# A change to a kernel

A Trainium2 kernel in raw Bass. Each change is traced through the code before it is run; then its result is given, and at the end why.

## The inputs

From the reference program:

~~~python
kernel_name = 'mk_seq_preln_d2_jaxref_r4_a28b4e'
~~~

The reference program's inputs, by name, type and shape:

~~~text
L0_attn_x: float32 [8, 512, 256]
L0_attn_Wqkv: float32 [768, 256]
L0_attn_bqkv: float32 [768]
L0_attn_Wproj: float32 [256, 256]
L0_attn_bproj: float32 [256]
L0_ffn_gate_w: float32 [256, 8]
L0_ffn_w1: float32 [8, 256, 1024]
L0_ffn_b1: float32 [8, 1024]
L0_ffn_w2: float32 [8, 1024, 256]
L0_ffn_b2: float32 [8, 256]
L1_attn_W_Q: float32 [16, 256, 1]
L1_attn_W_K: float32 [16, 256, 1]
L1_attn_W_V: float32 [16, 256, 64]
L1_attn_W_O: float32 [256, 64, 16]
L1_attn_ln1_w: float32 [256]
L1_attn_ln1_b: float32 [256]
L1_attn_ln2_w: float32 [256]
L1_attn_ln2_b: float32 [256]
L1_attn_W1: float32 [256, 1024]
L1_attn_b1: float32 [1024]
L1_attn_W2: float32 [1024, 256]
L1_attn_b2: float32 [256]
L1_ffn_router_w: float32 [256, 64]
L1_ffn_router_b: float32 [64]
L1_ffn_w1: float32 [64, 256, 64]
L1_ffn_b1: float32 [64, 64]
L1_ffn_w2: float32 [64, 64, 256]
L1_ffn_b2: float32 [64, 256]
L1_ffn_sw1: float32 [2, 256, 512]
L1_ffn_sb1: float32 [2, 512]
L1_ffn_sw2: float32 [2, 512, 256]
L1_ffn_sb2: float32 [2, 256]
~~~

## The kernel

This version passes the check below. Parts that the changes do not touch are left out, as marked.

~~~python
from contextlib import ExitStack
import numpy as np
import concourse.bass as bass
from concourse import mybir
F32 = mybir.dt.float32
F32R = mybir.dt.float32r
BF16 = mybir.dt.bfloat16
I32 = mybir.dt.int32
U32 = mybir.dt.uint32
ALU = mybir.AluOpType
ACT = mybir.ActivationFunctionType
AX = mybir.AxisListType
P = 128
B, S, D = 8, 512, 256
TOKENS = B * S
NT = TOKENS // P
TB = S // P
KC = D // P
# ... lines 19 to 25 left out
        self.sem = ctx.enter_context(nc.semaphore(name))
        self.name, self.per_turn, self.base, self.n = name, per_turn, base, 0
    def tick(self, amount=1):
        self.n += amount
        return amount
    def at(self, count, turn=None):
        return (0 if turn is None else turn * self.per_turn) + (self.base + count)
    def close(self):
        assert self.per_turn in (0, self.n), (self.name, self.n)
# ... lines 35 to 50 left out
def attention0_phase(nc, g, t):
    W3 = 3 * D
    with ExitStack() as ctx:
# ... lines 54 to 57 left out
        def sig(name, per_turn=0):
            return Signal(ctx, nc, "a0_" + name, per_turn)
# ... lines 60 to 65 left out
        HALF = P // 2
# ... lines 67 to 128 left out
        xT_done, xT_hi, xT_lo = sig("xT_done", KC), sig("xT_hi", KC), sig("xT_lo", KC)
# ... lines 130 to 177 left out
        def _(sp):
# ... lines 179 to 189 left out
            for j in range(2):
                rows = slice(j * HALF, (j + 1) * HALF)
                for u in range(2):
                    cut = slice(u * HALF, (u + 1) * HALF)
# ... lines 194 to 225 left out
        def _(dve):
# ... lines 227 to 265 left out
            def low_parts(s, k):
                for c in range(KC):
                    dve.wait_ge(xT_hi.sem, xT_hi.at(c + 1, s))
                    dve.tensor_tensor(xnT_lo[:, c, :], ring[k][:, c * S:(c + 1) * S], xnT_hi[:, c, :],
                                      ALU.subtract).then_inc(xT_lo.sem, xT_lo.tick())
            def biased(s, m, n, k):
                dve.wait_ge(qkv_done.sem, qkv_done.at(n + 1, s))
                dve.tensor_tensor(qk[:, n].rearrange("p q h d -> p (q h d)"), ring[k][:, 0:2 * D],
                                  bias_qkv[:, 0:2 * D],
                                  ALU.add).then_inc(qkv_taken.sem, qkv_taken.tick())
                dve.tensor_tensor(v_heads[m][:, n, :, 0:DH0], ring[k][:, 2 * D:W3].rearrange("p (h d) -> p h d", h=H0),
                                  bias_qkv[:, 2 * D:W3].rearrange("p (h d) -> p h d",
                                                                  h=H0), ALU.add).then_inc(qkv_taken.sem, qkv_taken.tick())
            def prepare():
# ... lines 280 to 283 left out
                free = att[:, :, :, :].rearrange("p (a q) h d -> p a q h d", a=2)
# ... lines 285 to 288 left out
            def low_att(s, k):
                for c in range(KC):
                    dve.wait_ge(attT_hi.sem, attT_hi.at(c + 1, s))
                    dve.tensor_tensor(xnT_lo[:, c, :], ring[k][:, c * S:(c + 1) * S], xnT_hi[:, c, :],
                                      ALU.subtract).then_inc(attT_lo.sem, attT_lo.tick())
            def add_proj(s, k):
                dve.wait_ge(bias_added.sem, bias_added.at(TB, s))
                for n in range(TB):
                    dve.wait_ge(proj_done.sem, proj_done.at(n // 2 * 2 + 2, s))
                    dve.tensor_tensor(g.x[:, s * TB + n, :], g.x[:, s * TB + n, :], tokens(k, n), ALU.add).then_inc(proj_added.sem,
                            proj_added.tick())
            def body(s, m, before, more):
                if more:
                    norm(s + 1)
                for what, r in ORDER:
# ... lines 304 to 318 left out
                    if what == "a2":
# ... lines 320 to 324 left out
                        dve.scalar_tensor_tensor(out=at[:, :, :, 1], in0=top[r % 2][:, :, :], scalar=-1.0,
                                                 in1=at[:, :, :,
                                                        0], op0=ALU.mult, op1=ALU.subtract).then_inc(max_ready.sem, max_ready.tick())
# ... lines 328 to 344 left out
        def _(act):
            def high_parts(s, k):
                for c in range(KC):
                    act.wait_ge(xT_done.sem, xT_done.at(c + 1, s))
                    act.activation(xnT_hi[:, c, :], ring[k][:, c * S:(c + 1) * S], ACT.Copy).then_inc(xT_hi.sem, xT_hi.tick())
# ... lines 350 to 380 left out
        def _(pe):
            def split_product(out, pairs):
                ops = [(l[a], r_[b]) for l, r_ in pairs for a, b in ((0, 0), (0, 1), (1, 0))]
# ... lines 384 to 393 left out
            def project(s, n, k):
                if n == 0:
                    pe.wait_ge(xT_lo.sem, xT_lo.at(KC, s))
# ... lines 397 to 414 left out
            def prepare():
                pe.wait_ge(w_split.sem, w_split.at(SPLITS))
                transpose_tokens(0, 0)
                for n in range(TB):
                    if n == 2:
                        pe.wait_ge(xT_lo.sem, xT_lo.at(KC, 0))
# ... lines 421 to 424 left out
            def wait_taken(what, r, s):
# ... lines 426 to 431 left out
                if what == "x":
                    pe.wait_ge(xT_lo.sem, xT_lo.at(KC, s + 1))
# ... lines 434 to 443 left out
            def body(s, m, before, more):
                pe.wait_ge(stacked.sem, stacked.at(2 * TB, s))
                absent = (() if before else ("t", "y")) + (() if more else ("x", "p"))
                for what, r in ORDER:
# ... lines 448 to 485 left out
                    elif what in ("a0", "a1", "a2"):
                        pe.wait_ge(evac.sem, evac.at(r + 1, s))
                        for tb, at in A_TILES[int(what[1])]:
                            diag = at + tb * P
                            for j in range(2):
                                rows = slice(j * HALF, (j + 1) * HALF)
                                pe.matmul(banks(k)[:, j, at:at + (tb + 1) * P], kq_T[rows, q_at(r), tb * P:(tb + 1) * P],
                                          kq_T[rows, k_at(r), 0:(tb + 1) * P], start=True, stop=False)
                            for u, cut in ((0, slice(0, P)), (1, slice(HALF, P))):
                                for j in range(2):
                                    rows = slice(j * HALF, (j + 1) * HALF)
                                    last = pe.matmul(banks(k)[:, j, diag + cut.start:diag + cut.stop], half_eye[rows, u, :],
                                                     mask_ts[rows, u, cut], start=False, stop=(u == 1))
                        last.then_inc(scores.sem, scores.tick())
                    elif what in ("b0", "b1", "b2"):
                        if what == "b0":
                            pe.wait_ge(max_evac.sem, max_evac.at(r + 1, s))
                        for sblk, at in B_TILES[int(what[1])]:
                            for j in range(2):
                                rows = slice(j * HALF, (j + 1) * HALF)
                                pe.matmul(banks(k)[:, j, at:at + S - sblk * P], kq_T[rows, k_at(r), sblk * P:(sblk + 1) * P],
                                          qT_max[r % 2][rows, sblk * P:S], start=True, stop=False)
                            for u, cut in ((0, slice(0, HALF)), (1, slice(0, P))):
                                for j in range(2):
                                    rows = slice(j * HALF, (j + 1) * HALF)
                                    last = pe.matmul(banks(k)[:, j, at + cut.start:at + cut.stop], half_eye[rows, u, :],
                                                     mask_st[rows, u, cut], start=False, stop=(u == 1))
                        last.then_inc(shifted.sem, shifted.tick())
                    elif what in ("v0", "v1", "v2", "v3"):
                        group, sblk = r // 2, int(what[1])
                        if sblk == 0:
# ... lines 517 to 519 left out
                            elif before:
# ... lines 521 to 525 left out
                                             probs[pair % 3][:, j, PROBS_AT[sblk]:PROBS_AT[sblk] + S - sblk * P],
                                             start=(sblk == 0), stop=(sblk == TB - 1))
                        if sblk == TB - 1:
                            last.then_inc(heads_done.sem, heads_done.tick())
                    elif what == "o":
                        pe.wait_ge(heads_out.sem, heads_out.at(r // 2 + 1, s))
                        for n in range(TB):
                            last = pe.transpose(pT[:, n * P:(n + 1) * P], heads_T[:, n * P:(n + 1) * P], g.ident[:, :])
                        last.then_inc(heads_turned.sem, heads_turned.tick())
            def finish():
                pe.wait_ge(probs_ready.sem, probs_ready.at(3 * PAIRS, B - 1))
                transpose_att(B - 1, 0)
                project_att(B - 1, 1)
            turns(pe, prepare, body, finish)
E0, F0 = 8, 1024
# ... lines 541 to 547 stand in the diff
    with ExitStack() as ctx:
        def sb(name, shape, dt=F32):
            return ctx.enter_context(nc.sbuf_tensor("r0_" + name, shape, dt))
        def sig(name, per_turn=0, base=0):
            return Signal(ctx, nc, "r0_" + name, per_turn, base)
        gate_raw = sb("gate_raw", [P, KC, E0])
        gate_hi, gate_lo = sb("gate_hi", [P, KC, E0], F32R), sb("gate_lo", [P, KC, E0], F32R)
        tri_raw, tri, ones = sb("tri_raw", [P, P]), sb("tri", [P, P], BF16), sb("ones", [P, P], BF16)
        expert_ids, slot_ids = sb("expert_ids", [P, NT, E0]), sb("slot_ids", [1, MAPPED, E0])
        stats, mv = sb("stats", [P, NT, 6]), sb("mv", [P, NT, 2])
        var, rstd, newton, half, three_halves = (sb(n_, [P, NT]) for n_ in ("var", "rstd", "newton", "half", "three_halves"))
        yT_hi, yT_lo = ([sb(f"yT_{part}{q}", [P, KC, S], F32R) for q in range(2)] for part in ("hi", "lo"))
        y_now = [sb(f"y_now{q}", [P, TB, D]) for q in range(2)]
        masked = sb("masked", [P, NT, E0])
        y_kept = sig("y_kept", 2, 2)
        logits = sb("logits", [P, NT, E0])
        A, C = sb("A", [P, NT, E0]), sb("C", [P, NT, E0])
        pick = [sb(f"pick{k}", [P, NT, E0]) for k in range(2)]
        best = [sb(f"best{k}", [P, NT]) for k in range(2)]
        first = sb("first", [P, NT])
        both = [sb(f"both{k}", [P, NT, E0], BF16) for k in range(3)]
        rank = sb("rank", [P, NT, E0])
        count, slots, slots_i = sb("count", [P, E0]), sb("slots", [P, E0]), sb("slots_i", [P, E0], I32)
        upto, base, one8 = sb("upto", [P, E0]), sb("base", [P, E0]), sb("one8", [P, E0])
# ... lines 572 to 578 left out
        y_ready, transposed, hi_ready, lo_ready = sig("y_ready", 2 * TB), sig("transposed", 2 * KC), sig("hi_ready",
# ... lines 580 to 615 left out
        def _(dve):
# ... lines 617 to 626 left out
            dve.tensor_scalar(var[:, :], mv[:, :, 1], EPS, None, ALU.add).then_inc(stat_step.sem, stat_step.tick())
# ... lines 628 to 636 left out
            dve.tensor_tensor(gate_lo[:, :, :], gate_raw[:, :, :], gate_hi[:, :, :], ALU.subtract).then_inc(split.sem,
# ... lines 638 to 640 left out
            with dve.Fori(0, B // 2) as i:
                for q in range(2):
                    dve.wait_ge(y_kept.sem, y_kept.at(q - 1, i))
                    for n in range(TB):
                        at = (i * 2 + q) * TB + n
                        dve.tensor_scalar(y_now[q][:, n, :], g.x[:, at, :], mv[:, bass.ds(at, 1), 0], rstd[:, bass.ds(at, 1)],
                                          ALU.subtract, ALU.mult).then_inc(y_ready.sem, y_ready.tick())
                for q in range(2):
                    for c in range(KC):
                        dve.wait_ge(hi_ready.sem, hi_ready.at(q * KC + c + 1, i))
                        dve.tensor_tensor(yT_lo[q][:, c, :], yT_ps[q][:, c * S:(c + 1) * S], yT_hi[q][:, c, :],
                                          ALU.subtract).then_inc(lo_ready.sem, lo_ready.tick())
# ... lines 653 to 660 left out
            for k in range(2):
# ... lines 662 to 666 left out
                dve.scalar_tensor_tensor(out=C[:, :, :], in0=expert_ids[:, :, :], scalar=float(-E0), in1=A[:, :, :],
                                         op0=ALU.add, op1=ALU.mult).then_inc(route_step.sem, route_step.tick())
# ... lines 669 to 671 left out
                dve.tensor_scalar(first[:, :], first[:, :], float(E0), None, ALU.add).then_inc(route_step.sem,
# ... lines 673 to 677 left out
                if k == 0:
                    dve.tensor_scalar(A[:, :, :], pick[0][:, :, :], -2.0 * HUGE, HUGE, ALU.mult,
                                      ALU.add).then_inc(route_step.sem, route_step.tick())
# ... lines 681 to 685 left out
            dve.tensor_tensor(first[:, :], best[1][:, :], best[0][:, :], ALU.subtract).then_inc(exp_step.sem, exp_step.tick())
            dve.wait_ge(exp_step.sem, exp_step.at(exp_step.n))
            dve.tensor_tensor(both[0][:, :, :], pick[0][:, :, :], pick[1][:, :, :], ALU.add).then_inc(route_step.sem,
# ... lines 689 to 691 left out
            while hop < NT:
                dst = both[1 + k % 2]
                dve.tensor_copy(dst[:, 0:hop, :], src[:, 0:hop, :]).then_inc(route_step.sem, route_step.tick())
                dve.tensor_tensor(dst[:, hop:NT, :], src[:, hop:NT, :], src[:, 0:NT - hop, :],
                                  ALU.add).then_inc(route_step.sem, route_step.tick())
# ... lines 697 to 705 left out
            dve.tensor_copy(count[:, :], count_ps[:, 0:E0]).then_inc(route_step.sem, route_step.tick())
            dve.wait_ge(route_step.sem, route_step.at(route_step.n))
            dve.tensor_scalar(slots_i[:, :], count[:, :], float(SLOT_TOKENS - 1), None, ALU.add).then_inc(route_step.sem,
# ... lines 709 to 715 left out
            dve.tensor_tensor_scan(upto[:, :], one8[:, :], slots[:, :], 0.0, ALU.mult, ALU.add).then_inc(route_step.sem,
                    route_step.tick())
            dve.wait_ge(route_step.sem, route_step.at(route_step.n))
            dve.tensor_tensor(base[:, :], upto[:, :], slots[:, :], ALU.subtract).then_inc(route_step.sem, route_step.tick())
            dve.wait_ge(route_step.sem, route_step.at(route_step.n))
            dve.tensor_scalar(base[:, :], base[:, :], float(SLOT_TOKENS), None, ALU.mult).then_inc(route_step.sem,
                    route_step.tick())
            dve.wait_ge(route_step.sem, route_step.at(route_step.n))
            dve.tensor_tensor(rank[:, :, :], rank[:, :, :], base[:, :].unsqueeze(1).broadcast_to([P, NT, E0]),
                              ALU.add).then_inc(route_step.sem, route_step.tick())
            dve.wait_ge(route_step.sem, route_step.at(route_step.n))
            for k in range(2):
# ... lines 728 to 730 left out
                dve.tensor_reduce(row_f[:, :], A[:, :, :], AX.X, ALU.add).then_inc(route_step.sem, route_step.tick())
# ... lines 732 to 738 left out
            dve.tensor_reduce(over[:, :], o[:, :, :], AX.X, ALU.add).then_inc(route_step.sem, route_step.tick())
            dve.wait_ge(route_step.sem, route_step.at(route_step.n))
            dve.tensor_scalar(over[:, :], over[:, :], float(E0 - 1), None, ALU.min).then_inc(route_step.sem, route_step.tick())
# ... lines 742 to 745 left out
            dve.tensor_scalar(first[:, :], g.share[1][:, :], 1.0, None, ALU.add).then_inc(route_step.sem, route_step.tick())
# ... lines 747 to 753 left out
        def _(act):
            with act.Fori(0, B // 2) as i:
# ... lines 756 to 760 left out
                for q in range(2):
                    act.wait_ge(y_ready.sem, y_ready.at((q + 1) * TB, i))
                    act.activation(g.y[:, bass.ds((i * 2 + q) * TB, TB), :], y_now[q][:, :, :],
# ... lines 764 to 767 left out
        def _(pe):
            pe.wait_ge(split.sem, split.at(5))
            with pe.Fori(0, B // 2) as i:
                for q in range(2):
                    pe.wait_ge(y_ready.sem, y_ready.at((q + 1) * TB, i))
# ... lines 773 to 777 left out
                for q in range(2):
                    pe.wait_ge(lo_ready.sem, lo_ready.at((q + 1) * KC, i))
                    for n in range(TB):
                        cols = slice(n * P, (n + 1) * P)
                        ops = [(a[:, c, cols], b_[:, c, :]) for c in range(KC)
                               for a, b_ in ((yT_hi[q], gate_hi), (yT_hi[q], gate_lo), (yT_lo[q], gate_hi))]
                        for m, (l, r_) in enumerate(ops):
                            last = pe.matmul(lg_ps[q][:, n * E0:(n + 1) * E0], l, r_, start=(m == 0), stop=(m == len(ops) - 1))
                    last.then_inc(logits_done.sem, logits_done.tick())
            pe.wait_ge(picked.sem, picked.at(1))
            pe.matmul(rank_ps[:, 0:NT * E0], tri[:, :], both[0][:, :, :].rearrange("p n e -> p (n e)"), start=True, stop=False)
            total = g.total
            pe.matmul(rank_ps[:, E0:NT * E0], ones[:, :], total[:, 0:NT - 1, :].rearrange("p n e -> p (n e)"), start=False,
                      stop=True)
            pe.matmul(count_ps[:, 0:E0], ones[:, :], total[:, NT - 1, :], start=True, stop=True).then_inc(ranked.sem,
                    ranked.tick())
def experts0_phase(nc, g, t):
    with ExitStack() as ctx:
        def sb(name, shape, dt=F32):
            return ctx.enter_context(nc.sbuf_tensor("e0_" + name, shape, dt))
        def sig(name, per_turn=0, base=0):
            return Signal(ctx, nc, "e0_" + name, per_turn, base)
        w1, w2 = sb("w1", [P, KC, F0]), sb("w2", [P, FC0, D])
        w1_parts = [[sb(f"w1_{part}{k}", [P, KC, F0], F32R) for part in ("hi", "lo")] for k in range(2)]
        w2_parts = [[sb(f"w2_{part}{k}", [P, FC0, D], F32R) for part in ("hi", "lo")] for k in range(2)]
        b1, b2 = [sb(f"b1_{k}", [P, FC0]) for k in range(2)], [sb(f"b2_{k}", [P, D]) for k in range(2)]
        xs = [sb(f"xs{k}", [P, ST, D]) for k in range(2)]
        xT_hi, xT_lo = (sb(f"xT_{part}", [P, KC, SLOT_TOKENS], F32R) for part in ("hi", "lo"))
        h = sb("h", [P, FC0, SLOT_TOKENS])
        h_parts = [sb(f"h_{part}", [P, FC0, SLOT_TOKENS], F32R) for part in ("hi", "lo")]
        ys = [sb(f"ys{k}", [P, ST, D]) for k in range(2)]
        x_ps = ctx.enter_context(nc.psum_tensor("e0_x_ps", [P, KC * SLOT_TOKENS], F32))
# ... lines 810 to 820 stand in the diff
        h_hi, h_lo = sig("h_hi", 2 * BANKS, BANKS), sig("h_lo", 2 * BANKS, BANKS)
        y_done, y_ready = sig("y_done", 2, 1), sig("y_ready", 2 * ST, ST)
        stored = [sig(f"stored{k}", 16, 16) for k in range(2)]
        block = ctx.enter_context(nc.Block())
        rows_in = t["sorted_x"].rearrange("(s n p) d -> s p n d", p=P, n=ST)
# ... lines 826 to 837 stand in the diff
            sp.dma_start(w2[:, :, :], t["w2_0"][bass.ds(e, 1)].rearrange("o (c p) d -> p (o c) d",
                                                                         p=P)).then_inc(w2_loaded.sem, 16)
        def transpose_x(pe, kn):
            for c in range(KC):
                for n in range(ST):
                    at = c * SLOT_TOKENS + n * P
                    last = pe.transpose(x_ps[:, at:at + P], xs[kn][:, n, c * P:(c + 1) * P], g.ident[:, :])
            last.then_inc(x_transposed.sem, 1)
        flat = lambda ap: ap.rearrange("p c t -> p (c t)")
        @block.sync
        def _(sp):
            load(sp, 0, 0, lambda what: None)
# ... lines 850 to 862 stand in the diff
        def _(pool):
            for k in range(2):
                pool.dma_start(t["sorted_y"][SLOTS * SLOT_TOKENS + k * P:SLOTS * SLOT_TOKENS + (k + 1) * P, :],
                               g.x[:, 0, :]).then_inc(stored[k].sem, stored[k].base)
# ... lines 867 to 884 stand in the diff
                dve.memset(g.scratch[:, k:k + 1], 0.0).then_inc(sem.sem, sem.base)
            dve.memset(g.scratch[:, 8:9], 0.0).then_inc(x_transposed.sem, 1)
# ... lines 887 to 987 stand in the diff
F1 = 1024
FC1 = F1 // P
COS_EPS = 1e-6
def attention1_phase(nc, g, t):
    with ExitStack() as ctx:
        def sb(name, shape, dt=F32):
            return ctx.enter_context(nc.sbuf_tensor("a1_" + name, shape, dt))
        def ps(name):
            return ctx.enter_context(nc.psum_tensor("a1_" + name, [P, S], F32))
        def sig(name, per_turn=0, base=0):
            return Signal(ctx, nc, "a1_" + name, per_turn, base)
        QUAD = 32
        ROWS = QUAD + H1
        parts = lambda name, shape: [sb(f"{name}_{part}", shape, F32R) for part in ("hi", "lo")]
        wqk, wv, wo = parts("wqk", [P, KC, 2, ROWS]), parts("wv", [P, KC, HD1]), parts("wo", [P, HC, D])
        w1, w2 = parts("w1", [P, KC, F1]), parts("w2", [P, FC1, D])
        scale1, shift1, scale2, shift2 = (sb(n_, [P, KC]) for n_ in ("scale1", "shift1", "scale2", "shift2"))
        b1 = sb("b1", [P, FC1])
# ... lines 1006 to 1029 left out
        hidden = [running_hidden[:, 2 + m, :] for m in range(2)]
# ... lines 1031 to 1033 left out
        v_ps, run_ps, h_ps = [ps("v0_ps"), ps("v1_ps")], ps("run_ps"), ps("h_ps")
# ... lines 1035 to 1113 left out
        def _(pool):
# ... lines 1115 to 1128 left out
            def residual(s):
                for n in range(TB):
                    pool.wait_ge(mixed_ready.sem, mixed_ready.at(n + 1, s))
                    pool.tensor_tensor(g.x[:, s * TB + n, :], g.x[:, s * TB + n, :], mixed[:, n, :],
                                       ALU.add).then_inc(x_plus.sem, x_plus.tick())
            for n in range(STAGES):
                s, c, done, u = n // HC, n % HC, n - 1, n - BACK
                if 0 <= u < CHUNKS:
                    pool.wait_ge(hid_hi.sem, hid_hi.at(u + 1))
                    pool.tensor_tensor(hidden_parts[:, u % 2, 1, :], hidden[u % 2][:, :], hidden_parts[:, u % 2, 0, :],
                                       ALU.subtract).then_inc(hid_lo.sem, hid_lo.tick())
                if c == 2 and live(s - 1):
                    residual(s - 1)
                if 0 <= done < CHUNKS:
# ... lines 1143 to 1145 left out
                    pool.tensor_tensor(heads[done % 2][:, :], weighted[:, done % 2, 0, :], weighted[:, done % 2, 1, :],
                                       ALU.add).then_inc(heads_ready.sem, heads_ready.tick())
                    pool.wait_ge(heads_hi.sem, heads_hi.at(done + 1))
                    pool.tensor_tensor(head_parts[:, done % 2, 1, :], heads[done % 2][:, :], head_parts[:, done % 2, 0, :],
                                       ALU.subtract).then_inc(heads_lo.sem, heads_lo.tick())
# ... lines 1151 to 1153 left out
        def _(dve):
# ... lines 1155 to 1165 left out
            def low_weights(pieces):
                for m in pieces:
                    _, _, c, n = BIG[m]
                    dve.wait_ge(piece_hi.sem, piece_hi.at(m + 1))
                    dve.tensor_tensor(part_of(m, 1), raw(m, c, n), part_of(m, 0), ALU.subtract).then_inc(split.sem, split.tick())
            PIECES_AT = {8: (0, 1), 14: (2,), 20: (3,), 26: (4,)}
            for n in range(NT):
                dve.wait_ge(gathered[n % RING].sem, gathered[n % RING].at(32 * (n // RING + 1)))
                for k in range(2):
                    dve.scalar_tensor_tensor(out=g.x[:, n, :], in0=got(n, k), scalar=g.share[k][:, n:n + 1],
                                             in1=g.x[:, n, :], op0=ALU.mult, op1=ALU.add).then_inc(combined.sem, combined.tick())
# ... lines 1177 to 1184 left out
            dve.tensor_scalar(var[:, 0, :], mv[:, :, 1], EPS, None, ALU.add).then_inc(stat_step.sem, stat_step.tick())
            dve.tensor_scalar(var[:, 1, :], mv[:, :, 1], 1.0 + EPS, EPS * EPS, ALU.mult, ALU.add).then_inc(stat_step.sem, stat_step.tick())
# ... lines 1187 to 1193 left out
            for k in range(2):
                dve.tensor_tensor(b2_rows[QUAD:QUAD + 1, k, :], b2_raw[:, :], b2_rows[0:1, 0, :],
                                  ALU.subtract).then_inc(stat_step.sem, stat_step.tick())
# ... lines 1197 to 1203 left out
            def front(s, m, at):
                if at == "norm":
                    for n in range(TB):
                        dve.tensor_scalar(zf[:, n, :], g.x[:, s * TB + n, :], mv[:, bass.ds(s * TB + n, 1), 0],
                                          token(twice, s, n),
                                          ALU.subtract, ALU.mult).then_inc(znF.sem, znF.tick())
                if at in ("low0", "low1"):
                    c = int(at[3])
                    dve.wait_ge(yF_hi.sem, yF_hi.at(c + 1, s))
                    dve.tensor_tensor(front_T[m][1][:, c, :], yT[:, c, :], front_T[m][0][:, c, :],
                                      ALU.subtract).then_inc(yF_lo.sem, yF_lo.tick())
                if at == "keys":
                    dve.wait_ge(trig_ready.sem, trig_ready.at(1, s))
                    dve.tensor_tensor_scan(run[0:ROWS, :], ones[0:ROWS, :].broadcast_to([ROWS, S]), trig[:, 1, :], 0.0,
                                           ALU.mult, ALU.add).then_inc(front_step.sem, front_step.tick())
# ... lines 1219 to 1226 left out
            def back(s, at):
                if at == "mix":
                    back_step.n = seeded2.n = 0
                    dve.wait_ge(wo_done.sem, wo_done.at(HC, s))
                    for n in range(TB):
                        dve.scalar_tensor_tensor(out=mixed[:, n, :], in0=g.x[:, s * TB + n, :], scalar=token(rstd, s, n),
                                                 in1=tile_of(wo_ps, n),
                                                 op0=ALU.mult, op1=ALU.add).then_inc(mixed_ready.sem, mixed_ready.tick())
# ... lines 1235 to 1242 left out
                    dve.tensor_scalar(var2[:, :], mv2[:, :, 1], EPS, None, ALU.add).then_inc(back_step.sem, back_step.tick())
# ... lines 1244 to 1251 left out
                if at == "low":
                    for c in range(KC):
                        dve.wait_ge(yB_hi.sem, yB_hi.at(c + 1, s))
                        dve.tensor_tensor(back_T[1][:, c, :], yT[:, c, :], back_T[0][:, c, :],
                                          ALU.subtract).then_inc(yB_lo.sem, yB_lo.tick())
# ... lines 1257 to 1318 left out
        def _(act):
# ... lines 1320 to 1329 left out
            def front(s, m, at):
                if at in ("turn0", "turn1"):
                    channels(s, int(at[4]), h_ps, trF, yF_full, yF_hi, front_T[m], scale1, shift1)
                if at == "angles":
# ... lines 1334 to 1337 left out
                    act.activation(trig[:, :, :], trig[:, :, :], ACT.Sin, scale=float(np.pi / 4),
                                   bias=phase[0:ROWS, :]).then_inc(trig_ready.sem, trig_ready.tick())
# ... lines 1340 to 1345 left out
            def hidden_chunk(u):
# ... lines 1347 to 1349 left out
                act.activation(hidden[u % 2][:, :], h_ps[:, :], ACT.Gelu_apprx_tanh,
                               bias=b1[:, u % FC1:u % FC1 + 1]).then_inc(hid_ready.sem, hid_ready.tick())
# ... lines 1352 to 1374 left out
        def _(pe):
            pe.wait_ge(split.sem, split.at(len(BIG)))
            TERMS = ((0, 0), (0, 1), (1, 0))
            def product(out, pairs):
                ops = [(l[a], r[b]) for l, r in pairs for a, b in TERMS]
# ... lines 1380 to 1490 left out
CH = ROUTED + SHARED
FAR = -3.0e38
def experts1_phase(nc, g, t, out):
    with ExitStack() as ctx:
# ... lines 1495 to 1498 left out
        def sig(name, per_turn=0, base=0):
            return Signal(ctx, nc, "e1_" + name, per_turn, base)
        parts = lambda name, shape: [sb(f"{name}_{part}", shape, F32R) for part in ("hi", "lo")]
        w1, w2 = parts("w1", [P, KC, CH * P]), parts("w2", [P, CH, D])
        BIASES = E1 + 2
        b2 = sb("b2", [P, D])
        b1 = sb("b1", [P, CH])
# ... lines 1506 to 1524 left out
        h_parts = [parts(f"h{k}", [P, S]) for k in range(2)]
        h_ps = [ps("h0_ps"), ps("h1_ps")]
        pro_ps = ps("pro_ps")
        y_ps = [ps(f"y{n}_ps") for n in range(TB)]
        small, staged, w_hi, w_ready = sig("small"), [sig(f"staged{k}") for k in range(2)], sig("w_hi"), sig("w_ready")
        x_loaded = sig("x_loaded", 16)
# ... lines 1531 to 1539 left out
        up_done, h_ready = sig("up_done", CH), sig("h_ready", CH)
        scaled = sig("scaled", ROUTED)
        h_hi, h_lo, down_done = sig("h_hi", CH), sig("h_lo", CH), sig("down_done", CH - 1)
        y_done, added = sig("y_done", TB), sig("added", TB, 1)
        res_loaded, stored = sig("res_loaded", 16), sig("stored", 16, 16)
# ... lines 1545 to 1780 left out
        def _(pe):
            pe.wait_ge(w_ready.sem, w_ready.at(AHEAD))
            TERMS = ((0, 0), (0, 1), (1, 0))
# ... lines 1784 to 1808 left out
            def body(i, more, first):
                pe.wait_ge(y_lo.sem, y_lo.at(KC, i))
                def up(c):
# ... lines 1812 to 1815 left out
                    ops = [(w1[a][:, k, c * P:(c + 1) * P], yT[b][:, k, :]) for k in range(KC) for a, b in TERMS]
# ... lines 1817 to 1847 left out
def build(nc, t, out):
    with ExitStack() as ctx:
# ... lines 1850 to 1854 left out
        t["sorted_x"] = nc.dram_tensor("sorted_x", [MAPPED * SLOT_TOKENS, D], F32, kind="Internal").ap()
# ... lines 1856 to 1933 left out
~~~

## The check

Each version is built for the chip and then run in the instruction-level simulator with its race detector on. The run must end, and the outputs must be finite and agree with the reference within bounds. A version can fail by a data race, a semaphore race, a deadlock, NaN or inf, wrong values, a read of memory that it has not written, or a refusal by the build. The simulator fills memory that was never written with NaN and refuses most reads of bytes that still belong to an earlier tile.

## Change 1, to the kernel above

~~~diff
--- before.py
+++ after.py
@@ -541,7 +541,7 @@
 FC0 = F0 // P
 SLOT_TOKENS = 256
 ST = SLOT_TOKENS // P
-SLOTS = TOKENS * 2 // SLOT_TOKENS + E0
+SLOTS = (TOKENS * 2 + E0 * (SLOT_TOKENS - 1)) // SLOT_TOKENS
 MAPPED = SLOTS + 1
 HUGE = 1.0e38
 def route0_phase(nc, g, t):
@@ -810,11 +810,13 @@
         h_ps = ctx.enter_context(nc.psum_tensor("e0_h_ps", [P, FC0 * SLOT_TOKENS], F32))
         y_ps = [ctx.enter_context(nc.psum_tensor(f"e0_y_ps{n}", [P, 512], F32)) for n in range(ST)]
         TURNS = SLOTS // 2
+        assert SLOTS == 2 * TURNS + 1
         PER_BANK = 512 // SLOT_TOKENS
         BANKS = FC0 // PER_BANK
         w1_loaded, w2_loaded = sig("w1_loaded", 32, 16), sig("w2_loaded", 32, 16)
-        rest_loaded = [sig("rest_loaded0", 48, 48), sig("rest_loaded1", 48, 0)]
-        w1_split, w2_hi, w2_lo = sig("w1_split", 4, 2), sig("w2_hi", 2, 1), sig("w2_lo", 2, 1)
+        x_loaded = sig("x_loaded", 32, 16)
+        rest_loaded = [sig("rest_loaded0", 32, 32), sig("rest_loaded1", 32, 0)]
+        w1_split, w2_hi, w2_lo = sig("w1_split", 6, 3), sig("w2_hi", 2, 1), sig("w2_lo", 2, 1)
         x_hi, x_lo = sig("x_hi", 2, 1), sig("x_lo", 2, 1)
         x_transposed = sig("x_transposed", 2, 2)
         h_done, h_ready = sig("h_done", 2 * BANKS, BANKS), sig("h_ready", 2 * FC0, FC0)
@@ -826,12 +828,13 @@
         rows_out = t["sorted_y"].rearrange("(s n p) d -> s p n d", p=P, n=ST)
         def load(sp, slot, kn, free):
             e = sp.value_load(g.slot_expert[0:1, bass.ds(slot, 1)], min_val=0, max_val=E0 - 1)
+            free("x")
+            sp.dma_start(xs[kn][:, :, :], rows_in[bass.ds(slot,
+                                                          1)].rearrange("o p n d -> p (o n) d")).then_inc(x_loaded.sem, 16)
             free("w1")
             sp.dma_start(w1[:, :, :], t["w1_0"][bass.ds(e, 1)].rearrange("o (c p) f -> p (o c) f",
                                                                          p=P)).then_inc(w1_loaded.sem, 16)
             free("rest")
-            sp.dma_start(xs[kn][:, :, :], rows_in[bass.ds(slot,
-                                                          1)].rearrange("o p n d -> p (o n) d")).then_inc(rest_loaded[kn].sem, 16)
             sp.dma_start(b1[kn][:, :], t["b1_0"][bass.ds(e, 1)].rearrange("o p c -> p (o c)")).then_inc(rest_loaded[kn].sem, 16)
             sp.dma_start(b2[kn][:, :], t["b2_0"][bass.ds(e, 1)].rearrange("o d -> (o d)").partition_broadcast(P)).then_inc(rest_loaded[kn].sem, 16)
             free("w2")
@@ -850,13 +853,14 @@
             with sp.Fori(0, TURNS) as i:
                 for k in range(2):
                     def free(what):
-                        if what == "w1":
-                            sp.wait_ge(w1_split.sem, w1_split.at(2 * k, i))
+                        if what == "x":
+                            sp.wait_ge(x_transposed.sem, x_transposed.at(k, i))
+                        elif what == "w1":
+                            sp.wait_ge(w1_split.sem, w1_split.at(3 * k, i))
                         elif what == "w2":
                             sp.wait_ge(w2_hi.sem, w2_hi.at(k, i))
                             sp.wait_ge(w2_lo.sem, w2_lo.at(k, i))
                         else:
-                            sp.wait_ge(x_transposed.sem, x_transposed.at(k - 1, i))
                             sp.wait_ge(y_ready.sem, y_ready.at(k * ST, i))
                     load(sp, i * 2 + (k + 1), 1 - k, free)
         @block.gpsimd
@@ -867,18 +871,22 @@
             pool.wait_ge(w2_hi.sem, w2_hi.at(0))
             pool.tensor_tensor(w2_parts[0][1][:, :, :], w2[:, :, :], w2_parts[0][0][:, :, :],
                                ALU.subtract).then_inc(w2_lo.sem, 1)
-            with pool.Fori(0, TURNS) as i:
-                for k in range(2):
+            def store_slot(k, i, slot, more):
+                if more:
                     pool.wait_ge(w2_hi.sem, w2_hi.at(k + 1, i))
                     pool.wait_ge(y_done.sem, y_done.at(k, i))
                     hi, lo = w2_parts[1 - k]
                     pool.tensor_tensor(lo[:, :, :], w2[:, :, :], hi[:, :, :], ALU.subtract).then_inc(w2_lo.sem, w2_lo.tick())
-                    pool.wait_ge(y_ready.sem, y_ready.at((k + 1) * ST, i))
-                    pool.dma_start(rows_out[bass.ds(i * 2 + k, 1)].rearrange("o p n d -> p (o n) d"),
-                                   ys[k][:, :, :]).then_inc(stored[k].sem, stored[k].tick(16))
+                pool.wait_ge(y_ready.sem, y_ready.at((k + 1) * ST, i))
+                pool.dma_start(rows_out[bass.ds(slot, 1)].rearrange("o p n d -> p (o n) d"),
+                               ys[k][:, :, :]).then_inc(stored[k].sem, stored[k].tick(16))
+            with pool.Fori(0, TURNS) as i:
+                for k in range(2):
+                    store_slot(k, i, i * 2 + k, True)
                 w2_lo.close()
+            store_slot(0, TURNS, SLOTS - 1, False)
             for k in range(2):
-                pool.wait_ge(stored[k].sem, 16 + 16 * TURNS)
+                pool.wait_ge(stored[k].sem, 16 + 16 * (TURNS + 1 - k))
         @block.vector
         def _(dve):
             for k, sem in enumerate((h_hi, h_lo, y_ready, h_ready, h_done, y_done)):
@@ -887,101 +895,120 @@
             dve.wait_ge(w1_loaded.sem, w1_loaded.at(0))
             dve.tensor_copy(w1_parts[0][0][:, :, :], w1[:, :, :]).then_inc(w1_split.sem, 1)
             dve.wait_ge(w1_split.sem, 1)
-            dve.tensor_tensor(w1_parts[0][1][:, :, :], w1[:, :, :], w1_parts[0][0][:, :, :],
-                              ALU.subtract).then_inc(w1_split.sem, 1)
+            halves = [slice(m * F0 // 2, (m + 1) * F0 // 2) for m in range(2)]
+            for f in halves:
+                dve.tensor_tensor(w1_parts[0][1][:, :, f], w1[:, :, f], w1_parts[0][0][:, :, f],
+                                  ALU.subtract).then_inc(w1_split.sem, 1)
             dve.wait_ge(x_hi.sem, x_hi.at(0))
             dve.tensor_tensor(flat(xT_lo[:, :, :]), x_ps[:, :], flat(xT_hi[:, :, :]), ALU.subtract).then_inc(x_lo.sem, 1)
-            with dve.Fori(0, TURNS) as i:
-                for k in range(2):
-                    hi, lo = w1_parts[1 - k]
-                    def hidden(b):
-                        cut = slice(PER_BANK * b, PER_BANK * (b + 1))
-                        dve.wait_ge(h_ready.sem, h_ready.at(k * FC0 + PER_BANK * (b + 1), i))
-                        dve.tensor_copy(h_parts[0][:, cut, :], h[:, cut, :]).then_inc(h_hi.sem, h_hi.tick())
-                        dve.wait_ge(h_hi.sem, h_hi.at(h_hi.n, i))
-                        dve.tensor_tensor(h_parts[1][:, cut, :], h[:, cut, :], h_parts[0][:, cut, :],
-                                          ALU.subtract).then_inc(h_lo.sem, h_lo.tick())
-                    dve.wait_ge(y_done.sem, y_done.at(k, i))
-                    hidden(0)
-                    hidden(1)
+            def slot(k, i, more):
+                hi, lo = w1_parts[1 - k]
+                def hidden(b):
+                    cut = slice(PER_BANK * b, PER_BANK * (b + 1))
+                    dve.wait_ge(h_ready.sem, h_ready.at(k * FC0 + PER_BANK * (b + 1), i))
+                    dve.tensor_copy(h_parts[0][:, cut, :], h[:, cut, :]).then_inc(h_hi.sem, h_hi.tick())
+                    dve.wait_ge(h_hi.sem, h_hi.at(h_hi.n, i))
+                    dve.tensor_tensor(h_parts[1][:, cut, :], h[:, cut, :], h_parts[0][:, cut, :],
+                                      ALU.subtract).then_inc(h_lo.sem, h_lo.tick())
+                def low_half(f):
+                    dve.tensor_tensor(lo[:, :, f], w1[:, :, f], hi[:, :, f], ALU.subtract).then_inc(w1_split.sem, w1_split.tick())
+                dve.wait_ge(y_done.sem, y_done.at(k, i))
+                hidden(0)
+                hidden(1)
+                if more:
                     dve.wait_ge(w1_loaded.sem, w1_loaded.at(16 * (k + 1), i))
                     dve.wait_ge(h_done.sem, h_done.at(k * BANKS, i))
                     dve.tensor_copy(hi[:, :, :], w1[:, :, :]).then_inc(w1_split.sem, w1_split.tick())
                     dve.wait_ge(w1_split.sem, w1_split.at(w1_split.n, i))
-                    hidden(2)
-                    hidden(3)
+                hidden(2)
+                hidden(3)
+                if more:
                     dve.wait_ge(x_hi.sem, x_hi.at(k + 1, i))
                     dve.tensor_tensor(flat(xT_lo[:, :, :]), x_ps[:, :], flat(xT_hi[:, :, :]),
                                       ALU.subtract).then_inc(x_lo.sem, x_lo.tick())
-                    dve.tensor_tensor(lo[:, :, :], w1[:, :, :], hi[:, :, :], ALU.subtract).then_inc(w1_split.sem,
-                            w1_split.tick())
-                    dve.wait_ge(y_done.sem, y_done.at(k + 1, i))
-                    dve.wait_ge(stored[k].sem, stored[k].at(0, i))
-                    dve.wait_ge(rest_loaded[k].sem, rest_loaded[k].at(48 * k, i))
-                    for n in range(ST):
-                        dve.tensor_tensor(ys[k][:, n, :], y_ps[n][:, 0:D], b2[k][:, :], ALU.add).then_inc(y_ready.sem,
-                                y_ready.tick())
+                    for f in halves:
+                        low_half(f)
+                dve.wait_ge(y_done.sem, y_done.at(k + 1, i))
+                dve.wait_ge(stored[k].sem, stored[k].at(0, i))
+                dve.wait_ge(rest_loaded[k].sem, rest_loaded[k].at(32 * k, i))
+                for n in range(ST):
+                    dve.tensor_tensor(ys[k][:, n, :], y_ps[n][:, 0:D], b2[k][:, :], ALU.add).then_inc(y_ready.sem,
+                            y_ready.tick())
+            with dve.Fori(0, TURNS) as i:
+                for k in range(2):
+                    slot(k, i, True)
                 for sem in (h_hi, h_lo, w1_split, x_lo, y_ready):
                     sem.close()
+            for sem in (h_hi, h_lo, y_ready):
+                sem.n = 0
+            slot(0, TURNS, False)
         @block.scalar
         def _(act):
             act.wait_ge(w2_loaded.sem, w2_loaded.at(0))
             act.activation(w2_parts[0][0][:, :, :], w2[:, :, :], ACT.Copy).then_inc(w2_hi.sem, 1)
             act.wait_ge(x_transposed.sem, x_transposed.at(0))
             act.activation(flat(xT_hi[:, :, :]), x_ps[:, :], ACT.Copy).then_inc(x_hi.sem, 1)
-            with act.Fori(0, TURNS) as i:
-                for k in range(2):
-                    act.wait_ge(rest_loaded[k].sem, rest_loaded[k].at(48 * k, i))
-                    for b in range(BANKS):
-                        act.wait_ge(h_done.sem, h_done.at(k * BANKS + b + 1, i))
-                        act.wait_ge(h_lo.sem, h_lo.at((k - 1) * BANKS + b + 1, i))
-                        for f in range(PER_BANK * b, PER_BANK * (b + 1)):
-                            at = f * SLOT_TOKENS
-                            act.activation(h[:, f, :], h_ps[:, at:at + SLOT_TOKENS], ACT.Gelu,
-                                           bias=b1[k][:, f:f + 1]).then_inc(h_ready.sem, h_ready.tick())
+            def slot(k, i, more):
+                act.wait_ge(rest_loaded[k].sem, rest_loaded[k].at(32 * k, i))
+                for b in range(BANKS):
+                    act.wait_ge(h_done.sem, h_done.at(k * BANKS + b + 1, i))
+                    act.wait_ge(h_lo.sem, h_lo.at((k - 1) * BANKS + b + 1, i))
+                    for f in range(PER_BANK * b, PER_BANK * (b + 1)):
+                        at = f * SLOT_TOKENS
+                        act.activation(h[:, f, :], h_ps[:, at:at + SLOT_TOKENS], ACT.Gelu,
+                                       bias=b1[k][:, f:f + 1]).then_inc(h_ready.sem, h_ready.tick())
+                if more:
                     act.wait_ge(x_transposed.sem, x_transposed.at(k + 1, i))
-                    act.wait_ge(h_done.sem, h_done.at((k + 1) * BANKS,
-                                                      i))
+                    act.wait_ge(h_done.sem, h_done.at((k + 1) * BANKS, i))
                     act.activation(flat(xT_hi[:, :, :]), x_ps[:, :], ACT.Copy).then_inc(x_hi.sem, x_hi.tick())
                     act.wait_ge(w2_loaded.sem, w2_loaded.at(16 * (k + 1), i))
                     act.wait_ge(y_done.sem, y_done.at(k, i))
                     act.activation(w2_parts[1 - k][0][:, :, :], w2[:, :, :], ACT.Copy).then_inc(w2_hi.sem, w2_hi.tick())
+            with act.Fori(0, TURNS) as i:
+                for k in range(2):
+                    slot(k, i, True)
                 for sem in (h_ready, w2_hi, x_hi):
                     sem.close()
+            slot(0, TURNS, False)
         @block.tensor
         def _(pe):
-            pe.wait_ge(rest_loaded[0].sem, rest_loaded[0].at(0))
+            pe.wait_ge(x_loaded.sem, x_loaded.at(0))
             transpose_x(pe, 0)
+            def slot(k, i, more):
+                pe.wait_ge(x_lo.sem, x_lo.at(k, i))
+                for b in range(BANKS):
+                    if b in (0, BANKS // 2):
+                        pe.wait_ge(w1_split.sem, w1_split.at(3 * k - (b == 0), i))
+                    pe.wait_ge(h_ready.sem, h_ready.at((k - 1) * FC0 + PER_BANK * (b + 1),
+                                                       i))
+                    for f in range(PER_BANK * b, PER_BANK * (b + 1)):
+                        ops = [(w1_parts[k][a][:, c, f * P:(f + 1) * P], (xT_hi, xT_lo)[m][:, c, :])
+                               for c in range(KC) for a, m in ((0, 0), (0, 1), (1, 0))]
+                        at = f * SLOT_TOKENS
+                        for m, (l, r) in enumerate(ops):
+                            last = pe.matmul(h_ps[:, at:at + SLOT_TOKENS], l, r, start=(m == 0), stop=(m == len(ops) - 1))
+                    last.then_inc(h_done.sem, h_done.tick())
+                if more:
+                    pe.wait_ge(x_loaded.sem, x_loaded.at(16 * (k + 1), i))
+                    transpose_x(pe, 1 - k)
+                pe.wait_ge(w2_hi.sem, w2_hi.at(k, i))
+                pe.wait_ge(w2_lo.sem, w2_lo.at(k, i))
+                pe.wait_ge(y_ready.sem, y_ready.at(k * ST, i))
+                for b in range(BANKS):
+                    pe.wait_ge(h_lo.sem, h_lo.at(k * BANKS + b + 1, i))
+                    for f in range(PER_BANK * b, PER_BANK * (b + 1)):
+                        for n in range(ST):
+                            for m, (a, w) in enumerate(((0, 0), (0, 1), (1, 0))):
+                                last = pe.matmul(y_ps[n][:, 0:D], h_parts[a][:, f, n * P:(n + 1) * P],
+                                                 w2_parts[k][w][:, f, :],
+                                                 start=(f == 0 and m == 0), stop=(f == FC0 - 1 and m == 2))
+                last.then_inc(y_done.sem, y_done.tick())
             with pe.Fori(0, TURNS) as i:
                 for k in range(2):
-                    pe.wait_ge(w1_split.sem, w1_split.at(2 * k, i))
-                    pe.wait_ge(x_lo.sem, x_lo.at(k, i))
-                    for b in range(BANKS):
-                        pe.wait_ge(h_ready.sem, h_ready.at((k - 1) * FC0 + PER_BANK * (b + 1),
-                                                           i))
-                        for f in range(PER_BANK * b, PER_BANK * (b + 1)):
-                            ops = [(w1_parts[k][a][:, c, f * P:(f + 1) * P], (xT_hi, xT_lo)[m][:, c, :])
-                                   for c in range(KC) for a, m in ((0, 0), (0, 1), (1, 0))]
-                            at = f * SLOT_TOKENS
-                            for m, (l, r) in enumerate(ops):
-                                last = pe.matmul(h_ps[:, at:at + SLOT_TOKENS], l, r, start=(m == 0), stop=(m == len(ops) - 1))
-                        last.then_inc(h_done.sem, h_done.tick())
-                    pe.wait_ge(rest_loaded[1 - k].sem, rest_loaded[1 - k].at(48, i))
-                    transpose_x(pe, 1 - k)
-                    pe.wait_ge(w2_hi.sem, w2_hi.at(k, i))
-                    pe.wait_ge(w2_lo.sem, w2_lo.at(k, i))
-                    pe.wait_ge(y_ready.sem, y_ready.at(k * ST, i))
-                    for b in range(BANKS):
-                        pe.wait_ge(h_lo.sem, h_lo.at(k * BANKS + b + 1, i))
-                        for f in range(PER_BANK * b, PER_BANK * (b + 1)):
-                            for n in range(ST):
-                                for m, (a, w) in enumerate(((0, 0), (0, 1), (1, 0))):
-                                    last = pe.matmul(y_ps[n][:, 0:D], h_parts[a][:, f, n * P:(n + 1) * P],
-                                                     w2_parts[k][w][:, f, :],
-                                                     start=(f == 0 and m == 0), stop=(f == FC0 - 1 and m == 2))
-                    last.then_inc(y_done.sem, y_done.tick())
+                    slot(k, i, True)
                 for sem in (h_done, y_done):
                     sem.close()
+            slot(0, TURNS, False)
 H1, DH1 = 16, 64
 HD1 = H1 * DH1
 HC = HD1 // P
~~~

### Trace

1. Hunks in order.
 - `SLOTS` gets a new formula; `MAPPED`, `sorted_x` and `slot_ids` follow it.
 - An `assert` on `SLOTS`; new semaphore `x_loaded` (per turn 32, base 16); `rest_loaded` goes from 48 to 32 per load; `w1_split` goes from (4, 2) to (6, 3).
 - `load` issues `xs` first, on its own semaphore, after `free("x")`; the sync waits change.
 - Pool: body becomes `store_slot`, one tail call, new final waits on `stored`.
 - DVE: low part of w1 in two halves; body becomes `slot`; counters reset; tail call.
 - ACT and PE: body becomes `slot` with `more`; PE waits on `x_loaded` and in two steps on `w1_split`; tail calls.

2. Constants. TOKENS = 4096, E0 = 8. Old SLOTS = 8192 // 256 + 8 = 40. New: (8192 + 8·255) // 256 = 10232 // 256 = 39. Are 39 slots always enough? The sum over experts of ceil(c/256) is at most (8192 + 2040)/256, so an integer of at most 39. TURNS = 19 and 39 = 2·19 + 1, so the assert holds. MAPPED = 40. The lines that fill `slot_ids` and `sorted_x` are left out; the ones shown size themselves by name. The dummy write to `sorted_y` covers rows 39·256 to 40·256, which is slot 39, the last of MAPPED.

3. Slots loaded. Slot 0 at the start, then `i * 2 + (k + 1)` for i = 0..18: slots 1..38. Slots stored: 0..37 in the loop, then `SLOTS - 1` = 38. Each is loaded once, computed once and stored once.

4. `xs` and `x_loaded`. Slot 0's load brings 16 and PE waits `at(0)` = 16. For i=0, k=0 the sync engine waits `x_transposed.at(0, 0)` = 2: the DVE memset gives 1 and the first `transpose_x` gives 1, so both are needed. Can slot 1's DMA increments help PE's wait for 16? No, they are issued after the transpose that follows that wait. PE in slot 0 then waits `at(16, 0)` = 32. Slot 2's load waits for 3, the transpose of slot 1, which has also passed x_loaded 32. Middle, i=9, k=1: sync waits 18+2+1 = 21, the transpose of slot 19; it loads slot 20 into `xs[0]`, last read by slot 18's transpose. One x load is in flight at a time, which matters because the Trainium skill warns that two DMAs sharing a semaphore can satisfy each other's count.

5. `rest_loaded`. Two DMAs of 16 each. For [0]: base 32, and `at(0, i)` = 32i+32 after i+1 loads. For [1]: base 0, and `at(32, i)` = 32i+32. Refill of `b1[1-k]`, `b2[1-k]` waits `y_ready.at(k*ST, i)`, the end of slot 2i+k-1, which read those buffers; that end comes after ACT's bias reads through `h_ready`, `h_lo` and `y_done`. At i=0, k=0 it is 2, given by the memset. PE loses its `rest_loaded` wait: it reads neither b1 nor b2, and ACT and DVE keep their own waits.

6. `w1_split`. Prologue: copy 1, halves 2 and 3, base 3. Loop: three ticks per slot, six per turn, so `close` holds. The self-wait after the copy is at 6i+3+3k+1. PE waits `3 * k - (b == 0)`: slot 0 gives 2 at b=0 and 3 at b=2. Which columns does bank b read? FC0 = 8, PER_BANK = 2, BANKS = 4; b=0,1 use f=0..3, columns 0..511, the first half exactly. b=2,3 use 512..1023. The high part is covered because the DVE waited on its completion before subtracting. Sync waits `at(3*k, i)`: both halves of slot n are done before `w1` is overwritten.

7. Writes into `w1_parts[1-k]` at slot n: DVE waits `h_done.at(k * BANKS, i)`, the matmuls of slot n-1, the previous readers of that pair. The low halves follow on the same engine. Readers of [k] are on other buffers.

8. `x_ps`, `xT_hi`, `xT_lo`. PE reaches `transpose_x(pe, 1 - k)` after `x_lo.at(k, i)`, so both readers of slot n's `x_ps` are finished. ACT overwrites `xT_hi` after `h_done.at((k + 1) * BANKS, i)`; DVE's `xT_lo` follows `x_hi`. Swapping PE's first two waits leaves both before the first matmul.

9. Deadlock. Load n+1 issues x after transpose n (PE slot n-1), w1 after the splits of n (DVE slot n-1), rest after y_ready n-1, w2 after the w2 splits of n. Could x in front of w1 close a cycle? DVE slot n needs w1 of n+1, which now also needs transpose n; that needs x of n, itself waiting on transpose n-1, plus the h matmuls of n-1. Those need hidden work and w1 splits from earlier slots only. Sync must also have ended load n, whose last wait is the w2 splits of n-1, made by ACT and Pool during slot n-2. Every edge points to older work.

10. Tail, k=0, i=19 (slot 38, parity 0, loaded into kn=0 at i=18, k=1, split into `w1_parts[0]` and `w2_parts[0]`).
 - PE: `x_lo` 38+1 = 39, supplied 1+38. `w1_split` 116 and 117, supplied 3+114. `w2_hi`, `w2_lo` 39. `y_ready` 78, supplied 2+76. `h_ready.at(-8+2(b+1))` = 304+2(b+1), slot 37's bank by bank, supplied up to 8+304.
 - ACT: `rest_loaded[0]` 640, 20 loads of 32. `h_done` 156+b+1. `h_lo` 152+b+1, made by slot 37.
 - DVE: `y_done` 39, then 40. With `sem.n = 0`, `h_hi.at(h_hi.n, 19)` is 156+n, n=1..4. Without the reset n would be 9; the reset line closes that. `stored[0].at(0, 19)` = 320 = 16+19·16.
 - Pool: `y_ready.at(2, 19)` = 80. Final waits: 16+320 = 336 for k=0 after 20 stores, 320 for k=1 after 19.

11. Is any skipped `more` part needed by the tail? Skipped: w1 splits, x splits, w2 splits, transpose of slot 39. None is read. Counters untouched by a reset (`h_done`, `h_ready`, `y_done`, `stored`) are used in waits only with explicit counts, and `close` is called before the tail. `at` with an integer turn is plain arithmetic, and `bass.ds(38, 1)` has the form `load` already uses with slot 0.

12. Space and rules. No new SBUF or PSUM tensor; banks unchanged (4 for h, 1 for x, 2 for y). One more semaphore; the total cannot be formed. The half slices are 3-D SBUF operands on the DVE, legal.

13. Weighing. The riskiest new access is PE reading the first half of `w1_parts[k][1]` at count 3k-1; the column split at 512 against f=0..3 closes it. Second is the shared `x_loaded`, closed by `x_transposed.at(k, i)`. What remains is unseen routing code that uses SLOTS or MAPPED. The forecast is a pass.

Verdict before the run: it passes the check (chance of passing: 88 in 100).

### Result

The version passed the check. It also gave the right result on a Trainium2 chip.

## Why change 1 passed

A near version failed with a semaphore race:

~~~text
SemaphoreRace: PE (I-6935) increments semaphore 162:e0_x_transposed from 1 to 2 and is not ordered after SP (I-19368)'s wait for it >= 1, which can be met by DVE (I-6656) (incremented it to 1) and also by this update: on hardware the wait may pass after either.
~~~

From that version to this one:

~~~diff
--- before.py
+++ after.py
@@ -855,5 +855,5 @@
                     def free(what):
                         if what == "x":
-                            sp.wait_ge(x_transposed.sem, x_transposed.at(k - 1, i))
+                            sp.wait_ge(x_transposed.sem, x_transposed.at(k, i))
                         elif what == "w1":
                             sp.wait_ge(w1_split.sem, w1_split.at(3 * k, i))
~~~

The riskiest place is the wait in front of slot 1's x load. `free("x")` now comes first in `load`, and every x load signals the one semaphore `x_loaded`.

`sp.wait_ge(x_transposed.sem, x_transposed.at(k, i))` asks for 2 at i=0, k=0. The DVE memset gives 1 and PE's first `transpose_x` gives the other, so both are needed.

The near version's `at(k - 1, i)` asks for 1. The message names that wait, the DVE increment to 1 and PE's from 1 to 2: either can meet it, and PE's is ordered neither after it nor after the DVE increment. The rule comes from the message.

The kernel before also used `k - 1`. There the wait followed `w1_split.at(2 * k, i)`, which is 2, and DVE issues its x_transposed memset before those splits. Likely that had already fixed which increment met the wait.

A second protection follows from the Trainium skill's DMA page, which says two DMAs in flight on one semaphore can fill each other's count. With a wait for 1, slots 0 and 1 could both be in flight while PE waits for 16, so PE might transpose a partly landed `xs[0]`. With `at(k, i)`, PE has passed its wait on the previous x load before the next is issued.

The trace in hindsight. The forecast was right. Step 4 decided it: it found that the wait for 2 needs the memset and the transpose, and that one x load is in flight at a time. Both are the properties the near version lacks. Step 2 left open whether the hidden routing code suits 39 slots, and step 12 could form no semaphore total; the passing run and the correct result on the chip settle both for this input. The tail values recount correctly: 116 and 117 for `w1_split`, 640 for `rest_loaded[0]`, 320 for `stored[0]` in the DVE wait, and 336 and 320 for Pool's final waits.

To carry over. When a wait is moved to the front of a sequence or a DMA is given a semaphore shared by both buffers, list for the first trip every increment that can meet the wait, and, where each wait counts one DMA more (not the total of those in flight), check that the previous DMA's consumer has passed its wait, or that the previous DMA has completed, before the next DMA is issued.
